# Setup phase of a three-layer decoder kernel: small parameter loads, the beta computation and the input row statistics rescheduled among the weight-preparation jobs

A Trainium2 kernel in raw Bass, reviewed for correctness before it was run.

## The reference

~~~python
import numpy as np
import jax
import jax.numpy as jnp
def _softmax(x, axis=-1):
    return jax.nn.softmax(x, axis=axis)
def _gelu(x):
    return jax.nn.gelu(x, approximate=True)
def _silu(x):
    return jax.nn.silu(x)
def _sigmoid(x):
    return jax.nn.sigmoid(x)
def _layernorm(x, axis=-1, eps=1e-05):
    m = jnp.mean(x, axis=axis, keepdims=True)
    v = jnp.var(x, axis=axis, keepdims=True)
    return (x - m) / jnp.sqrt(v + eps)
def _scatter_add(tgt, idx, src, axis=0):
    return tgt.at[idx].add(src)
def _segment_sum(src, seg, n):
    return jax.ops.segment_sum(src, seg, n)
kernel_name = 'mk_decoder_postln_d1_seqx_r8_1e11f3'
def setup_inputs(seed: int=0):
    np.random.seed(seed)
    _w = jnp.asarray
    def _rec_inputs():
        import jax
        import jax.numpy as jnp
        _rk = jax.random.key(seed)
        x = -0.0002928 + 1 * jax.random.normal(jax.random.fold_in(_rk, 1), (32, 64, 256), jnp.float32)
        _lenS = 64 - jax.random.randint(jax.random.fold_in(_rk, 7), (32,), 0, max(1, 64 // 4) + 1, jnp.int32)
        _lenS2 = 64 - jax.random.randint(jax.random.fold_in(_rk, 8), (32,), 0, max(1, 64 // 4) + 1, jnp.int32)
        _ctx_512P = jax.random.normal(jax.random.fold_in(_rk, 11), (32, 16, 64), jnp.float32)
        _ctx_512c = jax.random.dirichlet(jax.random.fold_in(_rk, 511), 0.3 * jnp.ones((16,), jnp.float32), (32, 64))
        _ctx_512t = jnp.einsum('bsk,bkd->bsd', _ctx_512c, _ctx_512P)
        _ctx_512t = _ctx_512t * jax.lax.rsqrt(jnp.mean(jnp.square(_ctx_512t)) + 1e-12) * 0.953939
        ctx_512 = 0.000227908 + 0.99994 * (_ctx_512t + 0.3 * jax.random.normal(jax.random.fold_in(_rk, 611), (32, 64, 64), jnp.float32))
        return (x, ctx_512)
    x, ctx_512 = _rec_inputs()
    def _L0_attn_setup():
        import jax, jax.numpy as jnp
        import numpy as np
        NUM_STEPS = 3
        NUM_HEADS = 8
        HEAD_DIM = 128
        EPS = 1e-05
        def layernorm(x, g, b):
            mu = jnp.mean(x, -1, keepdims=True)
            var = jnp.mean(jnp.square(x - mu), -1, keepdims=True)
            return (x - mu) * jax.lax.rsqrt(var + EPS) * g + b
        def entmax15(x):
            x = (x - jnp.max(x, -1, keepdims=True)) / 2.0
            xs = jnp.flip(jnp.sort(x, -1), -1)
            rho = jnp.arange(1, x.shape[-1] + 1, dtype=x.dtype)
            mean = jnp.cumsum(xs, -1) / rho
            meansq = jnp.cumsum(xs * xs, -1) / rho
            ss = rho * (meansq - jnp.square(mean))
            tau = mean - jnp.sqrt(jnp.clip((1.0 - ss) / rho, 0.0, None))
            support = jnp.sum(tau <= xs, -1, keepdims=True)
            tau_star = jnp.take_along_axis(tau, support - 1, -1)
            return jnp.square(jnp.clip(x - tau_star, 0.0, None))
        key = jax.random.key(seed)
        ks = jax.random.split(key, 6)
        B, S, Hd, Md, N = (2, 128, 256, 128, 256)
        THD = NUM_HEADS * HEAD_DIM
        return {'hidden': jax.random.normal(ks[0], (B, S, Hd), jnp.float32), 'memory': jax.random.normal(ks[1], (N, Md), jnp.float32), 'Wq': jax.random.normal(ks[2], (THD, Hd), jnp.float32) / np.float32(np.sqrt(Hd)), 'Wk': jax.random.normal(ks[3], (THD, Md), jnp.float32) / np.float32(np.sqrt(Md)), 'Wv': jax.random.normal(ks[4], (THD, Md), jnp.float32) / np.float32(np.sqrt(Md)), 'Wo': jax.random.normal(ks[5], (Hd, THD), jnp.float32) / np.float32(np.sqrt(THD)), 'log_beta': jnp.full((NUM_HEADS,), float(np.log(1.0 / np.sqrt(HEAD_DIM))), jnp.float32), 'g_state': jnp.ones((Hd,), jnp.float32), 'b_state': jnp.zeros((Hd,), jnp.float32), 'g_mem': jnp.ones((Md,), jnp.float32), 'b_mem': jnp.zeros((Md,), jnp.float32)}
    _L0_attn_all = _L0_attn_setup()
    _L0_attn_in = {k: v for k, v in _L0_attn_all.items() if k in ('memory', 'Wq', 'Wk', 'Wv', 'Wo', 'log_beta', 'g_state', 'b_state', 'g_mem', 'b_mem')}
    del _L0_attn_all
    def _L0_xattn_setup():
        import jax, jax.numpy as jnp
        import numpy as np
        B, S, L = (2, 128, 128)
        DIM_Q, H, K, D_C, D_CQ, R = (256, 16, 128, 64, 192, 64)
        def _rope_tables(seq_len, dim, dtype):
            inv_freq = 1.0 / 10000.0 ** (jnp.arange(0, dim, 2, dtype=dtype) / dim)
            t = jnp.arange(seq_len, dtype=dtype)
            freqs = t[:, None] * inv_freq[None, :]
            sin = jnp.repeat(jnp.sin(freqs), 2, axis=-1)
            cos = jnp.repeat(jnp.cos(freqs), 2, axis=-1)
            return (sin, cos)
        def _rotate_half(x):
            h = x.shape[-1] // 2
            return jnp.concatenate([-x[..., h:], x[..., :h]], axis=-1)
        key = jax.random.key(seed)
        ks = jax.random.split(key, 8)
        s_in = 1.0 / np.sqrt(DIM_Q)
        s_k = 1.0 / np.sqrt(K)
        s_cq = 1.0 / np.sqrt(D_CQ)
        s_c = 1.0 / np.sqrt(D_C)
        return {'hidden_q': jax.random.normal(ks[0], (B, S, DIM_Q), jnp.float32), 'kv_c': jax.random.normal(ks[1], (B, L, D_C), jnp.float32), 'Wq': jax.random.normal(ks[2], (H * K, DIM_Q), jnp.float32) * s_in, 'w_kc_q': jax.random.normal(ks[3], (H, K, D_CQ), jnp.float32) * s_k, 'w_kc_kv': jax.random.normal(ks[4], (H, K, D_C), jnp.float32) * s_k, 'W_qr': jax.random.normal(ks[5], (H, D_CQ, R), jnp.float32) * s_cq / np.sqrt(R), 'W_kr': jax.random.normal(ks[6], (H, D_C, R), jnp.float32) * s_c, 'Wo': jax.random.normal(ks[7], (DIM_Q, H * K), jnp.float32) * s_k}
    _L0_xattn_all = _L0_xattn_setup()
    _L0_xattn_in = {k: v for k, v in _L0_xattn_all.items() if k in ('Wq', 'w_kc_q', 'w_kc_kv', 'W_qr', 'W_kr', 'Wo')}
    del _L0_xattn_all
    def _L0_ffn_setup():
        import jax, jax.numpy as jnp
        import numpy as np
        key = jax.random.key(seed)
        k1, k2, k3, k4 = jax.random.split(key, 4)
        B, S, D_IN, D_OUT = (4, 512, 256, 256)
        x = jax.random.normal(k1, (B, S, D_IN), dtype=jnp.float32)
        weight = jax.random.normal(k2, (D_OUT, D_IN), dtype=jnp.float32) * 0.02
        scale_weight = jax.random.uniform(k3, (D_OUT,), dtype=jnp.float32, minval=0.5, maxval=1.5)
        bias = jax.random.normal(k4, (D_OUT,), dtype=jnp.float32) * 0.02
        return {'x': x, 'weight': weight, 'scale_weight': scale_weight, 'bias': bias}
    _L0_ffn_all = _L0_ffn_setup()
    _L0_ffn_in = {k: v for k, v in _L0_ffn_all.items() if k in ('weight', 'scale_weight', 'bias')}
    del _L0_ffn_all
    return {'x': x, 'ctx_512': ctx_512, 'L0_attn_memory': _L0_attn_in['memory'], 'L0_attn_Wq': _L0_attn_in['Wq'], 'L0_attn_Wk': _L0_attn_in['Wk'], 'L0_attn_Wv': _L0_attn_in['Wv'], 'L0_attn_Wo': _L0_attn_in['Wo'], 'L0_attn_log_beta': _L0_attn_in['log_beta'], 'L0_attn_g_state': _L0_attn_in['g_state'], 'L0_attn_b_state': _L0_attn_in['b_state'], 'L0_attn_g_mem': _L0_attn_in['g_mem'], 'L0_attn_b_mem': _L0_attn_in['b_mem'], 'L0_xattn_Wq': _L0_xattn_in['Wq'], 'L0_xattn_w_kc_q': _L0_xattn_in['w_kc_q'], 'L0_xattn_w_kc_kv': _L0_xattn_in['w_kc_kv'], 'L0_xattn_W_qr': _L0_xattn_in['W_qr'], 'L0_xattn_W_kr': _L0_xattn_in['W_kr'], 'L0_xattn_Wo': _L0_xattn_in['Wo'], 'L0_ffn_weight': _L0_ffn_in['weight'], 'L0_ffn_scale_weight': _L0_ffn_in['scale_weight'], 'L0_ffn_bias': _L0_ffn_in['bias']}
def reference(x, ctx_512, L0_attn_memory, L0_attn_Wq, L0_attn_Wk, L0_attn_Wv, L0_attn_Wo, L0_attn_log_beta, L0_attn_g_state, L0_attn_b_state, L0_attn_g_mem, L0_attn_b_mem, L0_xattn_Wq, L0_xattn_w_kc_q, L0_xattn_w_kc_kv, L0_xattn_W_qr, L0_xattn_W_kr, L0_xattn_Wo, L0_ffn_weight, L0_ffn_scale_weight, L0_ffn_bias):
    import jax
    import jax.numpy as jnp
    def _L0_attn_ref(hidden, memory, Wq, Wk, Wv, Wo, log_beta, g_state, b_state, g_mem, b_mem):
        import jax, jax.numpy as jnp
        import numpy as np
        NUM_STEPS = 3
        NUM_HEADS = 8
        HEAD_DIM = 128
        EPS = 1e-05
        def layernorm(x, g, b):
            mu = jnp.mean(x, -1, keepdims=True)
            var = jnp.mean(jnp.square(x - mu), -1, keepdims=True)
            return (x - mu) * jax.lax.rsqrt(var + EPS) * g + b
        def entmax15(x):
            x = (x - jnp.max(x, -1, keepdims=True)) / 2.0
            xs = jnp.flip(jnp.sort(x, -1), -1)
            rho = jnp.arange(1, x.shape[-1] + 1, dtype=x.dtype)
            mean = jnp.cumsum(xs, -1) / rho
            meansq = jnp.cumsum(xs * xs, -1) / rho
            ss = rho * (meansq - jnp.square(mean))
            tau = mean - jnp.sqrt(jnp.clip((1.0 - ss) / rho, 0.0, None))
            support = jnp.sum(tau <= xs, -1, keepdims=True)
            tau_star = jnp.take_along_axis(tau, support - 1, -1)
            return jnp.square(jnp.clip(x - tau_star, 0.0, None))
        B, S, _ = hidden.shape
        N = memory.shape[0]
        H, hd = (NUM_HEADS, HEAD_DIM)
        Q = layernorm(hidden, g_state, b_state) @ Wq.T
        mn = layernorm(memory, g_mem, b_mem)
        K = (mn @ Wk.T).reshape(N, H, hd).transpose(1, 0, 2)
        V = (mn @ Wv.T).reshape(N, H, hd).transpose(1, 0, 2)
        xi = Q.reshape(B, S, H, hd).transpose(0, 2, 1, 3)
        beta = jnp.exp(log_beta)[None, :, None, None]
        for _ in range(NUM_STEPS):
            scores = jnp.einsum('bhsd,hnd->bhsn', xi, K) * beta
            w = entmax15(scores)
            xi = jnp.einsum('bhsn,hnd->bhsd', w, V)
        out = xi.transpose(0, 2, 1, 3).reshape(B, S, H * hd) @ Wo.T
        return out
    def _L0_xattn_ref(hidden_q, kv_c, Wq, w_kc_q, w_kc_kv, W_qr, W_kr, Wo):
        import jax, jax.numpy as jnp
        import numpy as np
        B, S, L = (2, 128, 128)
        DIM_Q, H, K, D_C, D_CQ, R = (256, 16, 128, 64, 192, 64)
        def _rope_tables(seq_len, dim, dtype):
            inv_freq = 1.0 / 10000.0 ** (jnp.arange(0, dim, 2, dtype=dtype) / dim)
            t = jnp.arange(seq_len, dtype=dtype)
            freqs = t[:, None] * inv_freq[None, :]
            sin = jnp.repeat(jnp.sin(freqs), 2, axis=-1)
            cos = jnp.repeat(jnp.cos(freqs), 2, axis=-1)
            return (sin, cos)
        def _rotate_half(x):
            h = x.shape[-1] // 2
            return jnp.concatenate([-x[..., h:], x[..., :h]], axis=-1)
        b, s, _ = hidden_q.shape
        l = kv_c.shape[1]
        q_hk = (hidden_q @ Wq.T).reshape(b, s, H, K)
        q_big = jnp.einsum('bshk,hkq->bshq', q_hk, w_kc_q)
        sin, cos = _rope_tables(l, D_C, kv_c.dtype)
        kv_rope = kv_c * cos[None] + _rotate_half(kv_c) * sin[None]
        q_r = jnp.einsum('bshq,hqr->bhsr', q_big, W_qr)
        k_r = jnp.einsum('bld,hdr->bhlr', kv_rope, W_kr)
        scores = jnp.einsum('bhsr,bhlr->bhsl', q_r, k_r)
        attn = jax.nn.softmax(scores, axis=-1)
        ctx_c = jnp.einsum('bhsl,bld->bhsd', attn, kv_rope)
        ctx_lat = jnp.einsum('bhsd,hkd->bshk', ctx_c, w_kc_kv)
        out = ctx_lat.reshape(b, s, H * K) @ Wo.T
        return out
    def _L0_ffn_ref(x, weight, scale_weight, bias):
        import jax, jax.numpy as jnp
        import numpy as np
        w = weight * scale_weight[:, None]
        out = jnp.einsum('bsi,oi->bso', x, w) + bias
        return out
    x = _layernorm(x + _L0_attn_ref(x, L0_attn_memory, L0_attn_Wq, L0_attn_Wk, L0_attn_Wv, L0_attn_Wo, L0_attn_log_beta, L0_attn_g_state, L0_attn_b_state, L0_attn_g_mem, L0_attn_b_mem), axis=-1)
    x = _layernorm(x + _L0_xattn_ref(x, ctx_512, L0_xattn_Wq, L0_xattn_w_kc_q, L0_xattn_w_kc_kv, L0_xattn_W_qr, L0_xattn_W_kr, L0_xattn_Wo), axis=-1)
    x = _layernorm(x + _L0_ffn_ref(x, L0_ffn_weight, L0_ffn_scale_weight, L0_ffn_bias), axis=-1)
    return x
_drawn_inputs = setup_inputs
def setup_inputs(seed=0):
    import zlib
    import numpy as np
    out = dict(_drawn_inputs(seed))
    spreads = {'L0_attn_log_beta': (-2.4260151386260986, 0.2),
     'L0_attn_g_state': (1.0, 0.2),
     'L0_attn_b_state': (0.0, 0.1),
     'L0_attn_g_mem': (1.0, 0.2),
     'L0_attn_b_mem': (0.0, 0.1)}
    factors = {'L0_ffn_bias': 3.264}
    for name, (base, spread) in spreads.items():
        noise = np.random.default_rng([zlib.crc32(name.encode()), seed]).standard_normal(out[name].shape)
        drawn = base * np.exp(spread * noise) if base else spread * noise
        out[name] = jnp.asarray(drawn.astype(out[name].dtype))
    for name, factor in factors.items():
        out[name] = (out[name] * factor).astype(out[name].dtype)
    return out
~~~

## The kernel before

This version passed the check below.

Parts that the change does not touch are left out, as marked.

~~~python
from contextlib import ExitStack
import concourse.bass as bass
from concourse import mybir
P = 128
F32 = mybir.dt.float32
I32 = mybir.dt.int32
ALU = mybir.AluOpType
ACT = mybir.ActivationFunctionType
AX_X = mybir.AxisListType.X
RED_MAX = bass.bass_isa.ReduceOp.max
EPS = 1e-5
BATCH, SEQ, HID = 32, 64, 256
ROWS = BATCH * SEQ
TILES = ROWS // P
SLOTS = 4
PASSES = TILES // SLOTS
CT = HID // P
HEADS, MEM = 8, 256
NT = MEM // P
STEPS = 3
XH, XD, XQ, XR = 16, 64, 192, 64
PAIRS = XH // 2
QS = XQ // 2
N_SMALL = 9
U_MAX = 1.0 - MEM ** -0.5
QUICK = dict(evals=4, first=(0.909, 1.202, 0.152), slots=SLOTS)
GENERAL = dict(evals=8, first=(1.0, 1.0, 0.0), slots=1)
LAST_STEP = 3e-3
class Pipeline:
    def __init__(self, stages, period, slots=SLOTS):
        self.slots, self.passes = slots, TILES // slots
        self.order = []
        for j in range(slots):
            for pos, *what in stages:
                at = pos + j * period / slots
                late = at >= period
                self.order.append((at - period if late else at, not late, j, late, tuple(what)))
        self.order.sort(key=lambda r: r[:3])
        self.order = [(j, late, what) for _, _, j, late, what in self.order]
    def play(self, eng, run):
        def last_use(now, k, names):
            uses = [u for u, (_, _, what) in enumerate(self.order) if what[0] in names]
            first, last = isinstance(now, int) and now == 0, isinstance(now, int) and now == self.passes
            here = [u for u in uses if u < k and not (first and self.order[u][1]) and not (last and not self.order[u][1])]
            if here:
                j, late, what = self.order[here[-1]]
# ... lines 47 to 55 left out
        for k, (_, late, _) in enumerate(self.order):
            if not late:
                stage(0, k)
        with eng.Fori(1, self.passes) as now:
            for k in range(len(self.order)):
                stage(now, k)
# ... lines 62 to 85 left out
def prep_jobs():
# ... lines 87 to 96 left out
    jobs += [("score_step", h) for h in range(HEADS)]
    jobs += [("value_out", h) for h in range(HEADS)]
    return jobs
def decoder_kernel(nc, x, ctx_kv, memory, Wq, Wk, Wv, Wo, log_beta, g_state, b_state, g_mem, b_mem,
                   xWq, w_kc_q, w_kc_kv, W_qr, W_kr, xWo, ffn_w, ffn_scale, ffn_bias,
                   rope_cos, rope_sin, out):
    jobs = prep_jobs()
    job_no = {job: n for n, job in enumerate(jobs)}
    with ExitStack() as ctx:
        def sb(name, shape, dt=F32):
            return ctx.enter_context(nc.sbuf_tensor(name, shape, dt))
        def sem(name):
            return ctx.enter_context(nc.semaphore(name))
        def per_slot(name):
            return [sem(f"{name}{j}") for j in range(SLOTS)]
        rows = sb("rows", [P, TILES * HID])
        weights_s = sb("weights_s", [P, 3 * HEADS * 2 * HID])
        latent_q_w = sb("latent_q_w", [P, CT, XH * XD])
# ... lines 115 to 117 left out
        bias_rows = sb("bias_rows", [P, HID])
        beta = sb("beta", [P, HEADS])
        g_col, b_col = sb("g_col", [P, CT]), sb("b_col", [P, CT])
        gm_col, bm_col = sb("gm_col", [P, 1]), sb("bm_col", [P, 1])
        ffn_s = sb("ffn_s", [P, CT])
        cos_sb, sin_sb = sb("cos_sb", [P, 2, XD]), sb("sin_sb", [P, 2, XD])
        stats = sb("stats", [P, SLOTS, 6])
        mem_stats, mem_mv = sb("mem_stats", [P, NT, 6]), sb("mem_mv", [P, NT, 2])
        mem_var, mem_std, mem_rstd = (sb(n, [P, NT]) for n in ("mem_var", "mem_std", "mem_rstd"))
        tile_stats = sb("tile_stats", [P, TILES, 6])
        tile_mv = sb("tile_mv", [P, TILES, 2])
        tile_var, tile_std, tile_rstd = (sb(n, [P, TILES]) for n in ("tile_var", "tile_std", "tile_rstd"))
        small = {n: sb(n, [P, SLOTS, HEADS]) for n in
                 ("neg_max", "one_less_max", "resid_sum", "sum_mean", "sq_sum", "sq_root", "inv_sum", "gap", "delta",
# ... lines 132 to 201 left out
        banks = ctx.enter_context(nc.psum_tensor("banks", [P, 8, 512], F32))
        def pbank(b, n, *dims):
            view = banks[:, b:b + n, :].rearrange("p b n -> p (b n)")
            if not dims:
                return view
            names = "abc"[:len(dims)]
            return view.rearrange(f"p ({' '.join(names)}) -> p {' '.join(names)}",
                                  **{k: d for k, d in zip(names[1:], dims[1:])})
        ps_scores = pbank(0, 4, HEADS, MEM)
        ps_turn = pbank(4, 4, HEADS, NT, P)
        ps_turn_flat = pbank(4, 4)
        pl_q, pl_s, pl_p, pl_c = pbank(0, 2, PAIRS, P), pbank(2, 2, XH, XD), pbank(4, 2, PAIRS, P), pbank(6, 2, PAIRS, P)
        pd_turn = [pbank(j, 1, 4, P)[:, 0:CT, :] for j in range(SLOTS)]
        pd_dense = [pbank(4 + j, 1)[:, 0:HID] for j in range(SLOTS)]
        ld_mem, ld_kv, ld_wo, ld_wq, ld_small, ld_qr, ld_xo, ld_xq, ld_x, ld_ffn, ld_pad = (sem(n) for n in
            ("ld_mem", "ld_kv", "ld_wo", "ld_wq", "ld_small", "ld_qr", "ld_xo", "ld_xq", "ld_x", "ld_ffn", "ld_pad"))
        setup = sem("setup")
        prep_filled = sem("prep_filled")
        prep_emptied = [sem("prep_emptied_act"), sem("prep_emptied_dve")]
        prep_chain = sem("prep_chain")
        mem_var_ready, mem_std_ready, mem_ready, beta_ready, pad_ready, ffn_scaled_ready = (sem(n) for n in
            ("mem_var_ready", "mem_std_ready", "mem_ready", "beta_ready", "pad_ready", "ffn_scaled_ready"))
        x_stats_ready = sem("x_stats_ready")
        row_summed, row_stored = per_slot("row_summed"), per_slot("row_stored")
        norm_step, tile_var_ready, tile_std_ready = sem("norm_step"), sem("tile_var_ready"), sem("tile_std_ready")
        flag_step = sem("flag_step")
        kv_read = per_slot("kv_read")
        layer_1_sems = []
        def slot_sems(scope, name, slots=SLOTS):
            return [scope.enter_context(nc.semaphore(f"{name}{j}")) for j in range(slots)]
        def load_x(sp, done):
            sp.dma_start(rows[:, :].rearrange("p (t c) -> p t c", c=HID),
                         x.rearrange("(t p) c -> p t c", p=P)).then_inc(done, 16)
        def x_stats(dve, loaded):
            dve.wait_ge(loaded, 16)
            for t in range(TILES):
                ins = nc.vector.bn_stats(tile_stats[:, t, :], rows[:, HID * t:HID * (t + 1)])
            ins.then_inc(x_stats_ready, 1)
        def row_norms(dve, n, step, var_ready, std_ready):
            for t in range(TILES):
                ins = nc.vector.bn_aggr(tile_mv[:, t, :], tile_stats[:, t, :])
            ins.then_inc(step, 1)
            dve.wait_ge(step, 2 * n + 1)
            nc.vector.tensor_scalar(tile_var[:, :], tile_mv[:, :, 1], EPS, None, ALU.add).then_inc(var_ready, 1)
            dve.wait_ge(std_ready, n + 1)
            nc.vector.reciprocal(tile_rstd[:, :], tile_std[:, :]).then_inc(step, 1)
            dve.wait_ge(step, 2 * n + 2)
        def row_roots(act, n, var_ready, std_ready):
            act.wait_ge(var_ready, n + 1)
            nc.scalar.activation(tile_std[:, :], tile_var[:, :], ACT.Sqrt).then_inc(std_ready, 1)
        def at_tile(tile):
# ... lines 253 to 256 left out
        def store_row(pool, summed, stored_, tile, total, j):
            pool.wait_ge(summed[j], total + 1)
            if isinstance(tile, int):
                dst, st = rows[:, tile * HID:(tile + 1) * HID], tile_stats[:, tile, :]
            else:
                dst, st = rows[:, bass.ds(tile * HID, HID)], tile_stats_flat[:, bass.ds(tile * 6, 6)]
            nc.gpsimd.tensor_copy(dst, y_row[:, j, :]).then_inc(stored_[j], 1)
            nc.gpsimd.tensor_copy(st, stats[:, j, :]).then_inc(stored_[j], 1)
        with nc.Block() as block:
            @block.sync
            def _(sp):
                sp.dma_start(mem_raw, memory.rearrange("(t p) c -> p t c", p=P)).then_inc(ld_mem, 16)
                sp.dma_start(wk_raw, Wk.rearrange("(h p) c -> p h c", p=P)).then_inc(ld_kv, 16)
                sp.dma_start(wv_raw, Wv.rearrange("(h p) c -> p h c", p=P)).then_inc(ld_kv, 16)
                sp.dma_start(wo_raw, Wo.rearrange("(t p) c -> p t c", p=P)).then_inc(ld_wo, 16)
                sp.dma_start(wqr_raw, W_qr.rearrange("h q r -> (h q) r").rearrange("(t p) r -> p t r", p=P)).then_inc(ld_qr, 16)
                sp.dma_start(wkr_raw, W_kr.rearrange("h d r -> (h d) r").rearrange("(t p) r -> p t r", p=P)).then_inc(ld_qr, 16)
                sp.dma_start(xwo_raw, xWo.rearrange("(t p) c -> p t c", p=P)).then_inc(ld_xo, 16)
                sp.dma_start(xwq_raw, xWq.rearrange("(h p) c -> p h c", p=P)).then_inc(ld_xq, 16)
                sp.dma_start(kcq_raw, w_kc_q.rearrange("h k q -> k h q")).then_inc(ld_xq, 16)
                sp.dma_start(ffn_raw, ffn_w.rearrange("(t p) c -> p t c", p=P)).then_inc(ld_ffn, 16)
                sp.dma_start(wq_raw, Wq.rearrange("(h p) c -> p h c", p=P)).then_inc(ld_wq, 16)
                sp.wait_ge(pad_ready, 1)
                kp = kckv_pad.rearrange("p (g two) d -> p g two d", two=2)
                src = w_kc_kv.rearrange("(g two) k d -> k g two d", two=2)
                for odd in range(2):
                    sp.dma_start(kp[:, :, odd, odd * XD:(odd + 1) * XD], src[:, :, odd, :]).then_inc(ld_pad, 16)
                n_made = job_no[("b", 3)] + 1
                sp.wait_ge(prep_emptied[0], (n_made + 1) // 2)
                sp.wait_ge(prep_emptied[1], n_made // 2)
                load_x(sp, ld_x)
            @block.gpsimd
            def _(pool):
                nc.gpsimd.memset(kckv_pad, 0.0).then_inc(pad_ready, 1)
                pool.dma_start(beta[:, :], log_beta.rearrange("(a h) -> a h", a=1).to_broadcast([P, HEADS])).then_inc(ld_small, 16)
                for col, src in ((g_col, g_state), (b_col, b_state), (gm_col, g_mem), (bm_col, b_mem), (ffn_s, ffn_scale)):
                    pool.dma_start(col[:, :], src.rearrange("(t p) -> p t", p=P),
                                   allow_slow_non_contiguous=True).then_inc(ld_small, 16)
                pool.dma_start(bias_rows[:, :], ffn_bias.rearrange("(a n) -> a n", a=1).to_broadcast([P, HID])).then_inc(ld_small, 16)
                pool.dma_start(cos_sb[:, :, :], rope_cos.rearrange("p (b d) -> p b d", b=2)).then_inc(ld_small, 16)
                pool.dma_start(sin_sb[:, :, :], rope_sin.rearrange("p (b d) -> p b d", b=2)).then_inc(ld_small, 16)
                nc.gpsimd.memset(ident[:, :], 0.0).then_inc(setup, 1)
                pool.wait_ge(setup, 1)
                nc.gpsimd.affine_select(out=ident[:, :], in_=ident[:, :], compare_op=ALU.not_equal, fill=1.0, base=0,
                                        pattern=[[-1, P]], channel_multiplier=1).then_inc(setup, 1)
                nc.gpsimd.memset(unsettled[:, :, :], 0.0).then_inc(setup, 1)
                for n, path in enumerate((QUICK, GENERAL)):
                    nc.gpsimd.memset(neg_u_start[:, n, :], -path["first"][2]).then_inc(setup, 1)
                    nc.gpsimd.memset(first_scale[:, n, :], path["first"][0]).then_inc(setup, 1)
                for sems, n in ((row_stored, 2), (kv_read, 1)):
                    for s in sems:
                        pool.sem_inc(s, n)
                pool.wait_ge(ld_small, 16 * N_SMALL)
                pool.wait_ge(setup, 7)
            def evacuate(eng, which):
                def copy(dst, src):
                    if which == 0:
                        return nc.scalar.activation(dst, src, ACT.Copy)
                    return nc.vector.tensor_copy(dst, src)
                def scaled(dst, src, col):
                    if which == 0:
                        return nc.scalar.activation(dst, src, ACT.Copy, scale=col)
                    return nc.vector.tensor_scalar(dst, src, col, None, ALU.mult)
                for n, (kind, i) in enumerate(jobs):
                    if n % 2 != which:
                        continue
                    eng.wait_ge(prep_filled, n + 1)
                    bank = banks[:, n % 8, :]
                    half = bank.rearrange("p (a b) -> p a b", a=2)
                    if kind == "mem_t":
                        eng.wait_ge(ld_small, 16 * N_SMALL)
                        ins = nc.scalar.activation(mem_t, bank[:, 0:MEM], ACT.Identity,
                                                   scale=gm_col[:, 0:1], bias=bm_col[:, 0:1])
                    elif kind == "wk_t":
                        ins = copy(wk_t[:, 512 * i:512 * (i + 1)], bank)
                    elif kind == "wv_t":
                        ins = copy(wv_t[:, 512 * i:512 * (i + 1)], bank)
                    elif kind == "k_t":
                        ins = copy(k_t[:, 2 * i:2 * i + 2, :], half)
                    elif kind == "v_t":
                        ins = copy(v_t[:, 2 * i:2 * i + 2, :], half)
                    elif kind == "wo_t":
                        ins = copy(wo_t[:, 2 * i:2 * i + 2, :], half)
                    elif kind == "score_in":
                        if i < 2:
                            eng.wait_ge(beta_ready, 2)
                        ins = scaled(score_in_w[:, i, :, :], half, beta[:, i:i + 1])
                    elif kind == "score_step":
                        ins = scaled(score_step_w[:, i, :, :], half, beta[:, i:i + 1])
                    elif kind == "value_out":
                        ins = copy(value_out_w[:, i, :, :], half)
                    elif kind == "wqr_t":
                        ins = copy(wqr_t[0:XR, 512 * i:512 * (i + 1)], bank[0:XR, :])
                    elif kind == "wkr_t":
                        ins = copy(wkr_t[0:XR, 512 * i:512 * (i + 1)], bank[0:XR, :])
                    elif kind == "g":
                        ins = copy(g_sb[0:QS, 4 * i:4 * i + 4, :, :],
                                   bank[0:QS, :].rearrange("p (h t d) -> p h t d", h=4, t=2))
                    elif kind == "xwo_t":
                        if which == 1 and i in (0, 1):
                            eng.wait_ge(ld_ffn, 16)
                            for t in range(CT):
                                nc.vector.tensor_scalar(ffn_scaled[:, t, :], ffn_raw[:, t, :], ffn_s[:, t:t + 1], None,
                                                        ALU.mult).then_inc(ffn_scaled_ready, 1)
                        ins = copy(xwo_t[:, 2 * i:2 * i + 2, :], half)
                    elif kind == "j":
                        ins = copy(j_sb[0:QS, i % 4, :], bank[0:QS, :])
                    elif kind == "a":
                        ins = copy(latent_q_w[:, :, 4 * XD * i:4 * XD * (i + 1)], half)
                    elif kind == "b":
                        ins = copy(latent_o_w[:, 2 * i:2 * i + 2, :], half)
                    elif kind == "ffn_t":
                        ins = copy(ffn_wt[:, :, :], half)
                    ins.then_inc(prep_emptied[which], 1)
            @block.scalar
            def _(act):
                act.wait_ge(mem_var_ready, 1)
                nc.scalar.activation(mem_std[:, :], mem_var[:, :], ACT.Sqrt).then_inc(mem_std_ready, 1)
                act.wait_ge(ld_small, 16 * N_SMALL)
                nc.scalar.activation(beta[:, :], beta[:, :], ACT.Exp).then_inc(beta_ready, 1)
                act.wait_ge(beta_ready, 1)
                nc.scalar.activation(beta[:, :], beta[:, :], ACT.Copy, scale=0.5).then_inc(beta_ready, 1)
                evacuate(act, 0)
            @block.vector
            def _(dve):
                dve.wait_ge(ld_mem, 16)
                for t in range(NT):
                    nc.vector.bn_stats(mem_stats[:, t, :], mem_raw[:, t, :]).then_inc(prep_chain, 1)
                dve.wait_ge(prep_chain, NT)
                for t in range(NT):
                    nc.vector.bn_aggr(mem_mv[:, t, :], mem_stats[:, t, :]).then_inc(prep_chain, 1)
                dve.wait_ge(prep_chain, 2 * NT)
                nc.vector.tensor_scalar(mem_var[:, :], mem_mv[:, :, 1], EPS, None, ALU.add).then_inc(mem_var_ready, 1)
                dve.wait_ge(mem_std_ready, 1)
                nc.vector.reciprocal(mem_rstd[:, :], mem_std[:, :]).then_inc(prep_chain, 1)
                dve.wait_ge(prep_chain, 2 * NT + 1)
                for t in range(NT):
                    nc.vector.tensor_scalar(mem_hat[:, t, :], mem_raw[:, t, :], mem_mv[:, t, 0:1], mem_rstd[:, t:t + 1],
                                            ALU.subtract, ALU.mult).then_inc(mem_ready, 1)
                dve.wait_ge(beta_ready, 2)
                dve.wait_ge(ld_small, 16 * N_SMALL)
                evacuate(dve, 1)
                x_stats(dve, ld_x)
            @block.tensor
            def _(pe):
                def emptied(kind, i):
                    n = job_no[(kind, i)] + 1
                    pe.wait_ge(prep_emptied[0], (n + 1) // 2)
                    if n // 2:
                        pe.wait_ge(prep_emptied[1], n // 2)
                pe.wait_ge(setup, 2)
                for n, (kind, i) in enumerate(jobs):
                    if n >= 8:
                        pe.wait_ge(prep_emptied[n % 2], (n - 8) // 2 + 1)
                    bank = banks[:, n % 8, :]
                    mm = []
                    T = nc.tensor.transpose
# ... lines 414 to 419 left out
                    elif kind in ("wk_t", "wv_t"):
                        pe.wait_ge(ld_kv, 32)
                        raw = wk_raw if kind == "wk_t" else wv_raw
                        for q in range(4):
                            ins = T(bank[:, P * q:P * (q + 1)], raw[:, 4 * i + q, :], ident[:, :])
                    elif kind in ("k_t", "v_t"):
                        emptied("mem_t", 0)
                        w = wk_t if kind == "k_t" else wv_t
                        for q in range(2):
                            h = 2 * i + q
                            ins = M(bank[:, 256 * q:256 * (q + 1)], w[:, P * h:P * (h + 1)], mem_t, True, True)
                    elif kind == "wo_t":
                        pe.wait_ge(ld_wo, 16)
                        for q in range(2):
                            h = 2 * i + q
# ... lines 435 to 437 left out
                    elif kind == "score_in":
                        pe.wait_ge(ld_wq, 16)
                        for t in range(CT):
                            ins = M(bank[:, 256 * t:256 * (t + 1)], wq_raw[:, i, P * t:P * (t + 1)], k_t[:, i, :], True, True)
                    elif kind == "score_step":
                        for t in range(NT):
                            ins = M(bank[:, 256 * t:256 * (t + 1)], v_t[:, i, P * t:P * (t + 1)], k_t[:, i, :], True, True)
                    elif kind == "value_out":
                        for t in range(NT):
                            ins = M(bank[:, 256 * t:256 * (t + 1)], v_t[:, i, P * t:P * (t + 1)], wo_t[:, i, :], True, True)
                    elif kind == "wqr_t":
                        pe.wait_ge(ld_qr, 32)
                        for q in range(4):
                            ins = T(bank[0:XR, P * q:P * (q + 1)], wqr_raw[:, 4 * i + q, :], ident[:, :])
# ... lines 452 to 454 left out
                    elif kind == "g":
                        emptied("wkr_t", 1)
                        for q in range(4):
                            h = 4 * i + q
                            for t in range(2):
                                ins = M(bank[0:QS, P * q + XD * t:P * q + XD * (t + 1)],
                                        wqr_t[0:XR, XQ * h + QS * t:XQ * h + QS * (t + 1)],
                                        wkr_t[0:XR, XD * h:XD * (h + 1)], True, True)
                    elif kind == "xwo_t":
                        pe.wait_ge(ld_xo, 16)
                        for q in range(2):
                            h = 2 * i + q
# ... lines 467 to 469 left out
                    elif kind == "j":
                        if i >= 4:
                            emptied("a", i // 4 - 1)
                        pe.wait_ge(ld_xq, 32)
                        for t in range(2):
                            ins = M(bank[0:QS, 256 * t:256 * (t + 1)], kcq_raw[:, i, QS * t:QS * (t + 1)],
                                    xwq_raw[:, i, :], True, True)
                    elif kind == "a":
                        emptied("j", 4 * i + 3)
# ... lines 479 to 485 left out
                    elif kind == "b":
                        pe.wait_ge(ld_pad, 32)
                        emptied("xwo_t", 7)
                        for q in range(2):
# ... lines 490 to 500 left out
        def memory_attention(block, tag, evals, first, slots, always):
            pipe = memory_pipeline(evals, slots)
            def layer_sem(name):
                layer_1_sems.append(nc.alloc_semaphore(name=f"{tag}_{name}"))
# ... lines 505 to 524 left out
            PER = 3
            QUARTERS = 4
            T_PASS = QUARTERS * (STEPS + 1)
# ... lines 528 to 546 left out
            def part(engine):
                def wrap(body):
                    def run(eng):
                        if always:
                            return body(eng)
                        asked = eng.alloc_register(f"{tag}_asked")
                        eng.reg_load(asked, flag[0:1, 0:1])
                        with eng.If_ne(asked, 0):
                            body(eng)
                    return engine(run)
                return wrap
# ... lines 558 to 561 left out
            @part(block.scalar)
            def _(act):
                row_roots(act, 0, var_ready, std_ready)
                def run(p, before, j, what):
                    stage, s, e = what
                    if stage == "turn_in":
                        act.wait_ge(turned_in[j], p + 1)
                        for t in range(CT):
                            nc.scalar.activation(x_hat_t[:, j, t, :], ps_turn_flat[:, P * t:P * (t + 1)], ACT.Identity,
                                                 scale=g_col[:, t:t + 1], bias=b_col[:, t:t + 1]).then_inc(in_emptied[j], 1)
                    elif stage in ("resid_lo", "resid_hi"):
                        half = range(0, 4) if stage == "resid_lo" else range(4, HEADS)
                        if e == 0:
                            act.wait_ge(offset_ready[j], p * STEPS + (s + 1))
                            for h in half:
                                nc.scalar.activation(resid0[:, j, h, :], ps_scores[:, h, :], ACT.Relu,
                                                     bias=small["one_less_max"][:, j, h:h + 1]).then_inc(scores_used[j], 1)
                        else:
                            act.wait_ge(u_ready[j], p * (STEPS * evals) + (s * evals + e))
                            for h in half:
                                nc.scalar.activation(resid[:, j, h, :], resid0[:, j, h, :], ACT.Relu,
                                                     bias=small["neg_u"][:, j, h:h + 1]).then_inc(resid_ready[j], 1)
                    elif stage == "root":
                        act.wait_ge(sq_ready[j], p * (STEPS * evals) + (s * evals + e + 1))
                        nc.scalar.activation(small["sq_root"][:, j, :], small["sq_sum"][:, j, :], ACT.Sqrt,
                                             scale=(fb / fa) ** 2 if e == 0 else 1.0).then_inc(root_ready[j], 1)
                    elif stage == "square_weights":
                        for q in range(4):
                            act.wait_ge(weights_turned[j], p * (STEPS * 4) + (s * 4 + q + 1))
                            nc.scalar.activation(weights_t[:, j, 2 * q:2 * q + 2, :], ps_turn_flat[:, 512 * q:512 * (q + 1)]
                                                 .rearrange("p (h n) -> p h n", h=2), ACT.Square).then_inc(turn_emptied[j], 1)
                pipe.play(act, run)
            @part(block.vector)
            def _(dve):
                if not always:
                    x_stats(dve, x_loaded)
                    dve.wait_ge(x_stats_ready, 2)
                row_norms(dve, 0, step, var_ready, std_ready)
                def run(p, before, j, what):
                    stage, s, e = what
                    if stage == "norm_in":
                        src, mean, rstd = at_tile(p * slots + j)
                        nc.vector.tensor_scalar(x_hat[:, j, :], src, mean, rstd, ALU.subtract, ALU.mult).then_inc(hat_ready[j], 1)
                    elif stage == "row_max":
                        for q in range(4):
                            dve.wait_ge(scores_ready[j], p * (STEPS * 4) + (s * 4 + q + 1))
                            ins = nc.vector.tensor_reduce(small["neg_max"][:, j, 2 * q:2 * q + 2],
                                                          ps_scores[:, 2 * q:2 * q + 2, :], AX_X, ALU.max, negate=True)
                        ins.then_inc(max_ready[j], 1)
                        dve.wait_ge(max_ready[j], p * STEPS + (s + 1))
# ... lines 612 to 638 left out
                    elif stage == "norm_out":
                        src, _, _ = at_tile(p * slots + j)
                        dve.wait_ge(proj_ready[j], p + 1)
                        dve.wait_ge(stored_[j], p * 2 + 2)
                        nc.vector.tensor_tensor(y_row[:, j, :], ps_turn_flat[:, 0:HID], src, ALU.add).then_inc(turn_emptied[j], QUARTERS)
                        dve.wait_ge(turn_emptied[j], turn_count(p, "project", 0, QUARTERS))
                        nc.vector.bn_stats(stats[:, j, :], y_row[:, j, :]).then_inc(summed[j], 1)
                pipe.play(dve, run)
            @part(block.gpsimd)
            def _(pool):
# ... lines 649 to 651 left out
                def run(p, before, j, what):
# ... lines 653 to 680 left out
                    else:
                        nc.gpsimd.tensor_tensor(v["neg_u_raw"], v["neg_u"], v["delta"], ALU.add).then_inc(pool_step[j], 1)
                    if e == evals - 1 and always:
                        pool.wait_ge(pool_step[j], pool_count(p, s, e, 3))
                        nc.gpsimd.tensor_tensor(step2[:, j, :], v["delta"], v["delta"], ALU.mult).then_inc(settle_step[j], 1)
# ... lines 686 to 693 left out
            def _(pe):
                def run(p, before, j, what):
# ... lines 696 to 728 left out
                    elif stage == "project":
                        turn_free(pe, before, 3)
                        pe.wait_ge(turn_emptied[j], turn_count(p, "turn_weights", STEPS - 1, QUARTERS))
                        for h in range(HEADS):
                            for t in range(NT):
                                ins = nc.tensor.matmul(ps_turn_flat[:, 0:HID], weights_t[:, j, h, P * t:P * (t + 1)],
                                                       value_out_w[:, h, t, :], start=(h == 0 and t == 0),
                                                       stop=(h == HEADS - 1 and t == NT - 1))
                        ins.then_inc(proj_ready[j], 1)
                pipe.play(pe, run)
        with nc.Block() as block:
            memory_attention(block, "quick", **QUICK, always=True)
        with nc.Block() as block:
            @block.vector
# ... lines 743 to 758 left out
        with ExitStack() as scope, nc.Block() as block:
# ... lines 760 to 767 left out
            def _(sp):
                with sp.Fori(0, PASSES) as p:
                    for j in range(SLOTS):
                        sp.wait_ge(kv_read[j], p + 1)
                        src = ctx_kv.rearrange("b l d -> l b d")[:, bass.ds((p * SLOTS + j) * 2, 2), :]
                        for half in range(2):
                            sp.dma_start(kv_in[64 * half:64 * (half + 1), j, :, :], src).then_inc(kv_loaded[j], 16)
            @block.gpsimd
            def _(pool):
                nc.gpsimd.memset(kv_diag, 0.0).then_inc(diag_zero, 1)
                pool.wait_ge(diag_zero, 1)
                H = XD // 2
# ... lines 780 to 801 left out
            @block.scalar
            def _(act):
                row_roots(act, 1, tile_var_ready, tile_std_ready)
                def run(p, before, j, what):
                    stage = what[0]
                    if stage == "turn_x":
                        act.wait_ge(l2_turned[j], p + 1)
                        nc.scalar.activation(lat_x_t[:, j, :, :], pl_q[:, 0:2, :], ACT.Copy).then_inc(q_emptied[j], 1)
                        nc.scalar.activation(kv_diag_t[:, j, :, :], pl_q[:, 2:4, :], ACT.Copy).then_inc(q_emptied[j], 1)
                    elif stage == "queries":
                        for q in range(2):
                            act.wait_ge(queries_ready[j], p * 2 + (q + 1))
                            nc.scalar.activation(lat_q_t[:, j, 4 * q:4 * q + 4, :], pl_q[:, 4 * q:4 * q + 4, :],
                                                 ACT.Copy).then_inc(q_emptied[j], 1)
                    elif stage == "exp":
                        act.wait_ge(s_emptied[j], p + 1)
                        nc.scalar.activation(probs[:, j, :, :], probs[:, j, :, :], ACT.Exp).then_inc(exp_ready[j], 1)
                    elif stage == "turn_probs":
                        for q in range(2):
                            act.wait_ge(probs_turned[j], p * 2 + (q + 1))
                            nc.scalar.activation(probs_t[:, j, 4 * q:4 * q + 4, :], pl_p[:, 4 * q:4 * q + 4, :],
                                                 ACT.Copy).then_inc(p_emptied[j], 1)
                pipe2.play(act, run)
            @block.vector
            def _(dve):
                row_norms(dve, 1, norm_step, tile_var_ready, tile_std_ready)
                def run(p, before, j, what):
                    stage = what[0]
                    if stage == "fetch":
                        src, mean, rstd = at_tile(p * SLOTS + j)
                        nc.vector.tensor_scalar(lat_x[:, j, :], src, mean, rstd, ALU.subtract, ALU.mult).then_inc(lat_x_ready[j], 1)
                    elif stage == "shift":
                        dve.wait_ge(l2_scores_ready[j], p + 1)
                        nc.vector.tensor_reduce(row_nmax[:, j, :], pl_s, AX_X, ALU.max, negate=True).then_inc(nmax_ready[j], 1)
                        dve.wait_ge(nmax_ready[j], p + 1)
                        nc.vector.tensor_tensor(probs[:, j, :, :], pl_s,
# ... lines 838 to 917 left out
        with ExitStack() as scope, nc.Block() as block:
            x2_ready, biased, l3_turned, x2_t_ready, dense_ready, dense_read, out_ready, stored = (slot_sems(scope, n) for n in
                ("x2_ready", "biased", "l3_turned", "x2_t_ready", "dense_ready", "dense_read", "out_ready", "stored"))
            @block.scalar
            def _(act):
                row_roots(act, 2, tile_var_ready, tile_std_ready)
                def run(p, before, j, what):
                    if what[0] == "turn":
                        act.wait_ge(l3_turned[j], p + 1)
                        nc.scalar.activation(x2_t[:, j, :, :], pd_turn[j], ACT.Copy).then_inc(x2_t_ready[j], 1)
                pipe3.play(act, run)
                row_roots(act, 3, tile_var_ready, tile_std_ready)
            @block.vector
            def _(dve):
                row_norms(dve, 2, norm_step, tile_var_ready, tile_std_ready)
                def run(p, before, j, what):
                    if what[0] == "norm_in":
                        src, mean, rstd = at_tile(p * SLOTS + j)
                        nc.vector.tensor_scalar(x2[:, j, :], src, mean, rstd, ALU.subtract, ALU.mult).then_inc(x2_ready[j], 1)
                    elif what[0] == "residual":
                        dve.wait_ge(dense_ready[j], p + 1)
# ... lines 939 to 947 left out
                with dve.Fori(0, PASSES) as p:
                    for j in range(SLOTS):
                        src, mean, rstd = at_tile(p * SLOTS + j)
                        dve.wait_ge(stored[j], p * 16 + 16)
                        nc.vector.tensor_scalar(out_row[:, j, :], src, mean, rstd, ALU.subtract, ALU.mult).then_inc(out_ready[j], 1)
            @block.gpsimd
            def _(pool):
# ... lines 955 to 986 left out
_INS = ["x", "ctx_512", "L0_attn_memory", "L0_attn_Wq", "L0_attn_Wk", "L0_attn_Wv", "L0_attn_Wo", "L0_attn_log_beta",
# ... lines 988 to 990 left out
def rope_tables():
# ... lines 992 to 997 left out
    return [np.ascontiguousarray(np.tile(t.astype(np.float32), (2, 2))) for t in (cos, sin)]
def kernel(**inputs):
# ... lines 1000 to 1005 left out
    def add(name, a):
        arrays[f"in_{name}_dram"] = a
        args.append(nc.dram_tensor(f"in_{name}_dram", a.shape, mybir.dt.from_np(a.dtype), kind="ExternalInput").ap())
# ... lines 1009 to 1014 left out
    out = nc.dram_tensor("out_0_dram", (ROWS, HID), F32, kind="ExternalOutput").ap()
# ... lines 1016 to 1019 left out
~~~

## The change

The change shortens the serial start of the kernel. The two memory-norm columns get their own semaphore and go on the sync queue right behind the memory load, so the `mem_t` job no longer waits for all the small loads. The exponential of log_beta moves from the start of the scalar engine's stream to the first job that needs it. The row statistics of x are taken four tiles at a time between the last preparation jobs on the vector engine, instead of all sixteen after them.

~~~diff
--- before.py
+++ after.py
@@ -20,9 +20,9 @@
 STEPS = 3
 XH, XD, XQ, XR = 16, 64, 192, 64
 PAIRS = XH // 2
 QS = XQ // 2
-N_SMALL = 9
+N_SMALL = 7
 U_MAX = 1.0 - MEM ** -0.5
 QUICK = dict(evals=4, first=(0.909, 1.202, 0.152), slots=SLOTS)
 GENERAL = dict(evals=8, first=(1.0, 1.0, 0.0), slots=1)
 LAST_STEP = 3e-3
@@ -212,10 +212,10 @@
         ps_turn_flat = pbank(4, 4)
         pl_q, pl_s, pl_p, pl_c = pbank(0, 2, PAIRS, P), pbank(2, 2, XH, XD), pbank(4, 2, PAIRS, P), pbank(6, 2, PAIRS, P)
         pd_turn = [pbank(j, 1, 4, P)[:, 0:CT, :] for j in range(SLOTS)]
         pd_dense = [pbank(4 + j, 1)[:, 0:HID] for j in range(SLOTS)]
-        ld_mem, ld_kv, ld_wo, ld_wq, ld_small, ld_qr, ld_xo, ld_xq, ld_x, ld_ffn, ld_pad = (sem(n) for n in
-            ("ld_mem", "ld_kv", "ld_wo", "ld_wq", "ld_small", "ld_qr", "ld_xo", "ld_xq", "ld_x", "ld_ffn", "ld_pad"))
+        ld_mem, ld_affine, ld_kv, ld_wo, ld_wq, ld_small, ld_qr, ld_xo, ld_xq, ld_x, ld_ffn, ld_pad = (sem(n) for n in
+            ("ld_mem", "ld_affine", "ld_kv", "ld_wo", "ld_wq", "ld_small", "ld_qr", "ld_xo", "ld_xq", "ld_x", "ld_ffn", "ld_pad"))
         setup = sem("setup")
         prep_filled = sem("prep_filled")
         prep_emptied = [sem("prep_emptied_act"), sem("prep_emptied_dve")]
         prep_chain = sem("prep_chain")
@@ -231,11 +231,11 @@
             return [scope.enter_context(nc.semaphore(f"{name}{j}")) for j in range(slots)]
         def load_x(sp, done):
             sp.dma_start(rows[:, :].rearrange("p (t c) -> p t c", c=HID),
                          x.rearrange("(t p) c -> p t c", p=P)).then_inc(done, 16)
-        def x_stats(dve, loaded):
+        def x_stats(dve, loaded, tiles=range(TILES)):
             dve.wait_ge(loaded, 16)
-            for t in range(TILES):
+            for t in tiles:
                 ins = nc.vector.bn_stats(tile_stats[:, t, :], rows[:, HID * t:HID * (t + 1)])
             ins.then_inc(x_stats_ready, 1)
         def row_norms(dve, n, step, var_ready, std_ready):
             for t in range(TILES):
@@ -265,8 +265,11 @@
         with nc.Block() as block:
             @block.sync
             def _(sp):
                 sp.dma_start(mem_raw, memory.rearrange("(t p) c -> p t c", p=P)).then_inc(ld_mem, 16)
+                for col, src in ((gm_col, g_mem), (bm_col, b_mem)):
+                    sp.dma_start(col[:, :], src.rearrange("(t p) -> p t", p=P),
+                                 allow_slow_non_contiguous=True).then_inc(ld_affine, 16)
                 sp.dma_start(wk_raw, Wk.rearrange("(h p) c -> p h c", p=P)).then_inc(ld_kv, 16)
                 sp.dma_start(wv_raw, Wv.rearrange("(h p) c -> p h c", p=P)).then_inc(ld_kv, 16)
                 sp.dma_start(wo_raw, Wo.rearrange("(t p) c -> p t c", p=P)).then_inc(ld_wo, 16)
                 sp.dma_start(wqr_raw, W_qr.rearrange("h q r -> (h q) r").rearrange("(t p) r -> p t r", p=P)).then_inc(ld_qr, 16)
@@ -288,9 +291,9 @@
             @block.gpsimd
             def _(pool):
                 nc.gpsimd.memset(kckv_pad, 0.0).then_inc(pad_ready, 1)
                 pool.dma_start(beta[:, :], log_beta.rearrange("(a h) -> a h", a=1).to_broadcast([P, HEADS])).then_inc(ld_small, 16)
-                for col, src in ((g_col, g_state), (b_col, b_state), (gm_col, g_mem), (bm_col, b_mem), (ffn_s, ffn_scale)):
+                for col, src in ((g_col, g_state), (b_col, b_state), (ffn_s, ffn_scale)):
                     pool.dma_start(col[:, :], src.rearrange("(t p) -> p t", p=P),
                                    allow_slow_non_contiguous=True).then_inc(ld_small, 16)
                 pool.dma_start(bias_rows[:, :], ffn_bias.rearrange("(a n) -> a n", a=1).to_broadcast([P, HID])).then_inc(ld_small, 16)
                 pool.dma_start(cos_sb[:, :, :], rope_cos.rearrange("p (b d) -> p b d", b=2)).then_inc(ld_small, 16)
@@ -323,9 +326,9 @@
                     eng.wait_ge(prep_filled, n + 1)
                     bank = banks[:, n % 8, :]
                     half = bank.rearrange("p (a b) -> p a b", a=2)
                     if kind == "mem_t":
-                        eng.wait_ge(ld_small, 16 * N_SMALL)
+                        eng.wait_ge(ld_affine, 32)
                         ins = nc.scalar.activation(mem_t, bank[:, 0:MEM], ACT.Identity,
                                                    scale=gm_col[:, 0:1], bias=bm_col[:, 0:1])
                     elif kind == "wk_t":
                         ins = copy(wk_t[:, 512 * i:512 * (i + 1)], bank)
@@ -337,9 +340,15 @@
                         ins = copy(v_t[:, 2 * i:2 * i + 2, :], half)
                     elif kind == "wo_t":
                         ins = copy(wo_t[:, 2 * i:2 * i + 2, :], half)
                     elif kind == "score_in":
-                        if i < 2:
+                        if which == 0 and i in (0, 1):
+                            act = eng
+                            act.wait_ge(ld_small, 16 * N_SMALL)
+                            nc.scalar.activation(beta[:, :], beta[:, :], ACT.Exp).then_inc(beta_ready, 1)
+                            act.wait_ge(beta_ready, 1)
+                            nc.scalar.activation(beta[:, :], beta[:, :], ACT.Copy, scale=0.5).then_inc(beta_ready, 1)
+                        if i in (0, 1):
                             eng.wait_ge(beta_ready, 2)
                         ins = scaled(score_in_w[:, i, :, :], half, beta[:, i:i + 1])
                     elif kind == "score_step":
                         ins = scaled(score_step_w[:, i, :, :], half, beta[:, i:i + 1])
@@ -354,8 +363,9 @@
                                    bank[0:QS, :].rearrange("p (h t d) -> p h t d", h=4, t=2))
                     elif kind == "xwo_t":
                         if which == 1 and i in (0, 1):
                             eng.wait_ge(ld_ffn, 16)
+                            eng.wait_ge(ld_small, 16 * N_SMALL)
                             for t in range(CT):
                                 nc.vector.tensor_scalar(ffn_scaled[:, t, :], ffn_raw[:, t, :], ffn_s[:, t:t + 1], None,
                                                         ALU.mult).then_inc(ffn_scaled_ready, 1)
                         ins = copy(xwo_t[:, 2 * i:2 * i + 2, :], half)
@@ -367,16 +377,14 @@
                         ins = copy(latent_o_w[:, 2 * i:2 * i + 2, :], half)
                     elif kind == "ffn_t":
                         ins = copy(ffn_wt[:, :, :], half)
                     ins.then_inc(prep_emptied[which], 1)
+                    if which == 1 and kind == "value_out":
+                        x_stats(eng, ld_x, range(i // 2 * 4, i // 2 * 4 + 4))
             @block.scalar
             def _(act):
                 act.wait_ge(mem_var_ready, 1)
                 nc.scalar.activation(mem_std[:, :], mem_var[:, :], ACT.Sqrt).then_inc(mem_std_ready, 1)
-                act.wait_ge(ld_small, 16 * N_SMALL)
-                nc.scalar.activation(beta[:, :], beta[:, :], ACT.Exp).then_inc(beta_ready, 1)
-                act.wait_ge(beta_ready, 1)
-                nc.scalar.activation(beta[:, :], beta[:, :], ACT.Copy, scale=0.5).then_inc(beta_ready, 1)
                 evacuate(act, 0)
             @block.vector
             def _(dve):
                 dve.wait_ge(ld_mem, 16)
@@ -392,12 +400,9 @@
                 dve.wait_ge(prep_chain, 2 * NT + 1)
                 for t in range(NT):
                     nc.vector.tensor_scalar(mem_hat[:, t, :], mem_raw[:, t, :], mem_mv[:, t, 0:1], mem_rstd[:, t:t + 1],
                                             ALU.subtract, ALU.mult).then_inc(mem_ready, 1)
-                dve.wait_ge(beta_ready, 2)
-                dve.wait_ge(ld_small, 16 * N_SMALL)
                 evacuate(dve, 1)
-                x_stats(dve, ld_x)
             @block.tensor
             def _(pe):
                 def emptied(kind, i):
                     n = job_no[(kind, i)] + 1
@@ -594,9 +599,9 @@
             @part(block.vector)
             def _(dve):
                 if not always:
                     x_stats(dve, x_loaded)
-                    dve.wait_ge(x_stats_ready, 2)
+                    dve.wait_ge(x_stats_ready, 5)
                 row_norms(dve, 0, step, var_ready, std_ready)
                 def run(p, before, j, what):
                     stage, s, e = what
                     if stage == "norm_in":
~~~

## The check

The check is the build for the chip, then a run in the instruction-level simulator with its race detector on. The run must end, and the outputs must be finite and agree with the reference within bounds. The ways it can end:

A. it passes
B. a data race: two accesses to the same memory (SBUF, PSUM or DRAM) that nothing orders, a PSUM bank conflict among them
C. a semaphore race: a wait that different increments can meet, or an increment or clear that is not ordered with a wait and can change what the wait sees
D. deadlock or hang: instructions wait on each other for ever, whether the build finds the cycle, the simulator stops, or the run times out
E. NaN or inf turns up in an output or on the way
F. wrong values: finite, but they differ from the reference by more than the check allows
G. a read of memory that was never written or still holds another tile's data, or an access out of bounds
H. the build refuses the kernel: no space, an operand or instruction that the hardware rules do not allow, or a check of the builder such as low-precision accumulation
I. the chip stops the program with an error

## The review, before the run

**Small loads.** The gpsimd queue now issues beta, three columns (`g_col`, `b_col`, `ffn_s`), `bias_rows`, `cos_sb` and `sin_sb`. That is seven, and it matches `N_SMALL = 7`. Every wait on `ld_small` asks for 16 * 7 = 112, the full sum, so no partial count can satisfy it. `ld_affine` receives 2 * 16, and the reader asks for 32. The Trainium skill's "DMA: Bandwidth & Descriptors" page says only the full count means the data has landed, and both waits ask for that.

**Readers that lost the early wait.**
- `gm_col` and `bm_col` are read only in `mem_t`, after `eng.wait_ge(ld_affine, 32)`.
- `ffn_s` is read by the vector engine in `xwo_t`, which gains `eng.wait_ge(ld_small, 16 * N_SMALL)`.
- `beta` is covered below.
- `g_col`, `b_col`, `bias_rows` and the rope tables are used in later blocks. The pool stream still ends this block with `pool.wait_ge(ld_small, 16 * N_SMALL)`.

**Beta.** This place deserves the least trust, because `if which == 0 and i in (0, 1)` must fire exactly once. Two firings would apply Exp twice; none would leave `beta_ready` at 0 and hang both engines. It fires once if `score_in` 0 and 1 have opposite parity, as neighbours in `jobs` do.

The job order is partly hidden. From the shapes, the other kinds before `score_step` number 1+2+2+4+4+4+6+2+4+8+16+4+4+1 = 62. If `score_in` directly precedes `score_step`, as the late `ld_wq` load suggests, `score_in` 0 is job 62 on ACT and 1 is job 63 on DVE. The former `if i < 2` guard points to the same pairing.

If the parity were reversed, DVE would wait at `score_in` 0 while ACT serves `score_in` 1. PE needs only ACT's emptying of the job eight earlier to fill that bank, so there is no cycle.

Within ACT, Exp, the wait for 1, the halving and the wait for 2 are in order. DVE's first read waits for 2, and later `score_in` and `score_step` jobs follow in stream order.

**Row statistics.** `value_out` has eight consecutive jobs, so DVE gets four with `i // 2` = 0, 1, 2, 3, whichever parity it holds. The ranges are 0–3, 4–7, 8–11 and 12–15, which is all 16 tiles once. `x_stats_ready` therefore ends at 4. The general path adds one, matching `dve.wait_ge(x_stats_ready, 5)`. All increments come from DVE in order.

**Deadlock through `ld_x`.** DVE now blocks on `ld_x` in the middle of its job list. The sync engine issues that load after both `prep_emptied` counts cover `("b", 3)`. `value_out` is appended last, so `("b", 3)` is earlier. DVE increments `prep_emptied` for its `value_out` before calling `x_stats`, and has emptied every earlier odd job. ACT's even jobs up to `("b", 3)` need nothing that is still behind DVE. The pad load depends only on the pool memset.

**Buffer reuse.** `load_x` waits for the same jobs as before, so whatever staging shares space with `rows` is no more exposed. `bn_stats` reads `rows` after `ld_x` reaches 16 and writes `tile_stats`, a tensor of its own. Its next reader is in the following block, as before.

**PSUM.** The bank ring of eight and its two emptied counters are unchanged. The new work touches no bank.

**Shapes and build.** `g_mem` and `b_mem` are 128 long, so `"(t p) -> p t"` gives [128, 1] for `gm_col` and `bm_col`. These are fp32 without a cast, so the sync queue may carry them. One semaphore is added. The visible counts leave room in layer 1; layer 2's total is not fully visible, a small doubt.

**Numerics.** The operations and operands are the same; only their time changes. Nothing new is read unwritten.

Chances: A 92%, B 2%, C 1%, D 2%, E 0.5%, F 1%, G 0.5%, H 0.8%, I 0.2%.

Forecast: A

## The result

The version passed the check.

## Which parts matter

Each of these was run through the same check:

- the change without its part at lines 341 to 358 (from `if i < 2:`) of the kernel before: failed with a data race ("RaceCondition: Single-core race (core 0) / READ(ffn_s) without proper synchronization with prior op WRITE(ffn_s) that updates ld_small to 64, but this READ only waited on ld_small >= 0. The prior op is SDMA packets on SWDGE queue 0 (qPoolDynamic) engines 0,1,2,3,4,5,6,7,8,9,10,11,12,13,14,15 (#3 on engine 0). / Prior Instruction I-77 :  PL DMACopy out=[dt.float32@ffn_s_set:[[2, 128], [1, 2], [1, 1]]] in=[dt.float32@in_L0_ffn_scale_weight_dram_set:[[1, 128], [128, 2], [1, 1]]] queue=qPoolDynamic mode=Copy oob_is_err=True cce_op=AluOpType.bypass single_pac")
- the change without its part at lines 371 to 378 (from `@block.scalar`) of the kernel before: failed with a data race ("RaceCondition: Single-core race (core 0) / READ(beta) without proper synchronization with prior op WRITE(beta) which is Activation instruction #35, but this READ is only synchronized with Activation instructions through #31. / Prior Instruction I-174 : ACT Activation wait:S[ld_small]>=112 out=[dt.float32@beta_set:[[8, 128], [1, 8]]] in=[dt.float32@beta_set:[[8, 128], [1, 8]], 0, 1, 0] func=ActivationFunctionType.Exp  update:S[beta_ready]++1")
- the change without its part at lines 396 to 598 (from `dve.wait_ge(beta_ready, 2)`) of the kernel before: deadlocked ("DeadlockException: Deadlock detected! / simulate(): machine quiescent with 25 timeline(s) still parked — deadlock: /   core 0 I-113: parked on SemWait { wait: SyncWait { sync_type: semaphore, id: 113, ant_name: Some("prep_filled"), wait_mode: sem_ge_imm, wait_value: Some(7), wait_reg: None }, receive_overhead_ns: 8 }")

## Why

The change moves two column loads, the beta computation and the row statistics, and drops the waits on `ld_small` and `beta_ready` that stood before the scalar and vector engines' job lists. Each moved item has a wait where it now stands, and the old copy of the beta computation is gone together with the DVE's opening wait for it. Three runs with a part left out bear on the `ffn_s` wait, the single beta computation and the dropped DVE wait.

**`ffn_s`.** The vector engine used to pass `dve.wait_ge(ld_small, 16 * N_SMALL)` before any job. That line is gone. The new `eng.wait_ge(ld_small, 16 * N_SMALL)` in the `xwo_t` branch replaces it. The run without that part, which also drops the new `score_in` code, raced on `ffn_s`: the read "only waited on ld_small >= 0". The neighbouring `ld_ffn` wait covers `ffn_raw`, not `ffn_s`. The count is 7 DMAs, so 112, and it can be met only when all seven have landed.

**`beta` is computed once.** Exp and the halving now sit under `if which == 0 and i in (0, 1)`. The DVE's first read waits for `beta_ready` 2. With the old prologue kept as well, that wait is met by the prologue's two increments, so nothing orders the read against the second Exp's write of `beta`. The tool's report fits this: the prior write is activation #35, and the read is synchronised only through #31. The part printed does not name the reading engine, and ACT's own halving behind the second Exp is unordered in the same way, since its wait for 1 is met by the prologue too.

Counting from 1 in that run, Sqrt, Exp and Copy are #1 to #3. ACT's jobs 0, 2, …, 60 are then #4 to #34, so the second Exp is #35 if `score_in` 0 is job 62. To fill job 62, PE waits for `prep_emptied[0]` to reach (62 - 8) // 2 + 1 = 28, which is job 54, or #31. Both tool numbers fit a DVE read in job 63. Counting from 0 would shift the job by two and leave the parity unchanged.

**The DVE must not wait for `beta` up front.** In code order, the old `dve.wait_ge(beta_ready, 2)` stands before `evacuate(dve, 1)`. The increments now stand in ACT's `score_in` branch, far into ACT's job list. ACT reaches that branch only as PE fills banks, and the bank ring alone stops PE at job 9 until the DVE has emptied job 1.

With the old wait kept, the run deadlocked with a timeline waiting for `prep_filled` 7. A job `n` waits for `n + 1`, so this is job 6, which is even and belongs to ACT. The guard that stopped PE before the ring did is not settled by the lines printed.

**`ld_x` inside the job list.** The sync engine starts the load of x after `("b", 3)` has been emptied on both sides. The DVE first waits for `ld_x` after a `value_out`, the last kind appended, and after `ins.then_inc(prep_emptied[which], 1)`. Calling `x_stats` after a job earlier than `("b", 3)` could make the DVE wait for a load that waits for the DVE. That slip was not run.

**Tile coverage.** The DVE gets four of the eight `value_out` jobs, with `i // 2` equal to 0, 1, 2 and 3. The ranges cover tiles 0 to 15 once. With `i` in place of `i // 2`, two of the four ranges would lie past tile 15 and eight tiles would be left out; this was not run.

**`gm_col` and `bm_col`.** They have `ld_affine`, 2 * 16, and the reader asks for 32. No run left this part out.

**Not settled.** The wait for `x_stats_ready` 5 matches 4 + 1 increments, but it sits on the general path behind `eng.If_ne(asked, 0)`. Nothing shown says that the check's inputs take that branch. The deadlocked run, which also kept the old value 2, stopped before reaching it.

## On a chip

The quick path calls `row_norms` with no wait on `x_stats_ready`, so `bn_aggr` reads statistics that the same engine wrote, ordered, in the lines printed, only by the end of the first block. The Trainium skill's "VectorE: DVE Perf Modes" page says program order alone does not make a same-engine read after write safe on trn2. Whether the block boundary waits for completion there rests on nothing shown, though the kernel before relied on it in the same way.

## The review in hindsight

The forecast of A was right. Two steps decided it. "Readers that lost the early wait" went through the columns and tied `ffn_s` to the wait added in `xwo_t`; the run without that part raced on that very tensor. The beta step asked that the guard "must fire exactly once" and placed `score_in` 0 at job 62 on ACT by counting job kinds. The numbers #31 and #35 fit that placement.

One gap is real. The review never says why the DVE's opening `dve.wait_ge(beta_ready, 2)` had to go. For that wait it checked that each later reader had a replacement, not what keeping the wait would do. Tracing that wait against the new place of the increments would have shown the cycle the third run hit: the DVE empties nothing, PE stops, and ACT never reaches `score_in`.

The small doubt about the number of semaphores was closed by the build.

## What to carry to other kernels

When a semaphore's increments move later in one engine's stream, look at every wait on it: a wait left at the head of another engine's stream can close a cycle through the buffer ring. When a broad early wait is removed, list each tensor it covered and find the new wait before its first reader on every engine that reads it. When an in-place computation is moved, make sure that only one copy remains, since increments from the old copy can satisfy a wait meant for the new one.
